# A change to a kernel

A Trainium2 kernel in raw Bass. Each change is traced through the code before it is run; then its result is given, and at the end why.

## The inputs

From the reference program:

~~~python
kernel_name = 'mk_decoder_preln_d2_seqx_r4_66f58d'
~~~

The reference program's inputs, by name, type and shape:

~~~text
x: float32 [8, 512, 256]
ctx_1024: float32 [8, 512, 256]
mask_BxS2_bf1: bool [8, 512]
L0_attn_q_w: float32 [256, 256]
L0_attn_q_b: float32 [256]
L0_attn_k_w: float32 [256, 256]
L0_attn_k_b: float32 [256]
L0_attn_v_w: float32 [256, 256]
L0_attn_v_b: float32 [256]
L0_attn_pk_w: float32 [256, 256]
L0_attn_pk_b: float32 [256]
L0_attn_pv_w: float32 [256, 256]
L0_attn_pv_b: float32 [256]
L0_xattn_W_q: float32 [256, 256]
L0_xattn_W_kv: float32 [256, 512]
L0_xattn_W_c: float32 [256, 256]
L0_ffn_w_gate: float32 [1024, 256]
L0_ffn_w_up: float32 [1024, 256]
L0_ffn_w_down: float32 [256, 1024]
L1_attn_W_qkv: float32 [256, 3072]
L1_attn_W_out: float32 [1024, 256]
L1_xattn_Wq: float32 [256, 256]
L1_xattn_bq: float32 [256]
L1_xattn_Wk: float32 [256, 256]
L1_xattn_bk: float32 [256]
L1_xattn_Wv: float32 [256, 256]
L1_xattn_bv: float32 [256]
L1_xattn_Wo: float32 [256, 256]
L1_xattn_bo: float32 [256]
L1_ffn_router_W: float32 [256, 8]
L1_ffn_router_b: float32 [8]
L1_ffn_W1: float32 [8, 256, 1024]
L1_ffn_b1: float32 [8, 1024]
L1_ffn_W2: float32 [8, 1024, 256]
L1_ffn_b2: float32 [8, 256]
~~~

## The kernel

This version passes the check below. Parts that the changes do not touch are left out, as marked.

~~~python
from contextlib import ExitStack
import math
import numpy as np
import concourse.bass as bass
from concourse import mybir
F32 = mybir.dt.float32
BF16 = mybir.dt.bfloat16
F32R = mybir.dt.float32r
I32 = mybir.dt.int32
U32 = mybir.dt.uint32
U8 = mybir.dt.uint8
ALU = mybir.AluOpType
ACT = mybir.ActivationFunctionType
AX = mybir.AxisListType
P = 128
B, T, C = 8, 512, 256
NT = T // P
KC = C // P
NX = B * NT
H = 16
# ... lines 21 to 24 left out
    def __init__(self, sem, per, before=0):
        self.sem, self.per, self.before = sem, per, before
# ... lines 27 to 37 left out
class Space:
    def __init__(self, nc, ctx, name):
        self.nc, self.ctx, self.name, self.sems = nc, ctx, name, []
    def sb(self, name, shape, dt=F32):
        return self.ctx.enter_context(self.nc.sbuf_tensor(f"{self.name}_{name}", shape, dt))
    def ps(self, name, shape, dt=F32):
        return self.ctx.enter_context(self.nc.psum_tensor(f"{self.name}_{name}", shape, dt))
    def sem(self, name):
        self.sems.append(self.ctx.enter_context(self.nc.semaphore(f"{self.name}_{name}")))
        return self.sems[-1]
# ... lines 48 to 57 left out
def spread_attention(nc, name, x_mem, consts, wq_d, wk_d, wv_d, wo_d, ctx_d, rope, mask_d):
    D, R, PAIRS, GROUPS = 16, 2, H // 2, H // 4
# ... lines 60 to 65 left out
    SLOTS, BANKS, PTS = 3, 2, 10
    ident = consts["ident"]
    scale = float(D) ** -0.5
    at = {}
# ... lines 70 to 116 left out
        for part in range(KC):
            start[("qk", 0, n, part)] = t + 0.1 * part
    for m, t in enumerate((-29.2, -28.5)):
        for part in range(2):
# ... lines 121 to 123 left out
    def in_order(kinds, when=lambda st: at[st]):
        return sorted((st for st in at if st[0] in kinds), key=when)
    def counted(steps):
        return {st: n + 1 for n, st in enumerate(steps)}
    def finishing(steps):
        return [st for st in steps if st[0] not in last_part or st[3] == last_part[st[0]]]
    RINGED = ("norm", "qk", "rot", "v", "turn", "back", "out", "mt")
    BY_ACT = ("norm", "qk", "v", "back", "value")
    ACT_DMA = [("stack", 0, 0, 3), ("mdma", 0, 0)]
    pe_steps = in_order(RINGED + ("max", "exact", "value"))
    nth_full = counted(finishing([st for st in pe_steps if st[0] in RINGED]))
# ... lines 135 to 143 left out
    for n, st in enumerate(pe_steps):
        if st[0] in ("max", "exact"):
# ... lines 146 to 154 left out
    for st in pe_steps:
        if st[0] in ("max", "exact"):
# ... lines 157 to 159 left out
    def soon(st, lag):
        return min(at[st] + lag, next_use.get(st, 1e9) - 0.01)
    act_steps = in_order(("exact", "htok", "high", "mt") + BY_ACT)
    act_steps = sorted(act_steps + ACT_DMA, key=lambda st: -28.95 if st[0] == "stack" else at[st])
    act_steps = [st for st in act_steps if st in finishing(act_steps) and (st[0] != "value" or st[3] == NT - 1)]
    dve_kinds = ("rot", "turn", "out", "mt")
    dve_steps = finishing(in_order(("max", "stat") + dve_kinds, lambda st: soon(st, 0.3) if st[0] in dve_kinds else at[st]))
    dve_steps = sorted(dve_steps + [("cosine", 0, 0), ("rope", 0, 0), ("init", 0, 0), ("cast", 0, 0)],
                       key=lambda st: soon(st, 0.3) if st[0] in dve_kinds else at[st])
    nth_act = counted([st for st in act_steps if st[0] in BY_ACT])
    nth_dve = counted([st for st in dve_steps if st[0] in dve_kinds])
# ... lines 171 to 173 left out
    pool_steps = in_order(("root", "rope", "mall"))
# ... lines 175 to 177 left out
    pt_slot, pt_freed, pt_free = {}, {}, [(n, None) for n in range(PTS)]
    for st in pe_steps:
# ... lines 180 to 185 left out
    with ExitStack() as ctx:
        s = Space(nc, ctx, name)
        h_tok = x_mem[:, 0:NT, :]
        hT, cT = s.sb("hT", [P, KC, T]), s.sb("cT", [P, 2, KC, T])
        wq, wk, wv, wo = (s.sb(n, [P, KC, H * D]) for n in ("wq", "wk", "wv", "wo"))
# ... lines 191 to 197 left out
        PT = s.sb("PT", [P, PTS, R, T])
        V = s.sb("V", [P, 2, NT, H, 2 * D])
        Oraw, O, OT = s.sb("Oraw", [P, 2, T]), s.sb("O", [P, NT, C]), s.sb("OT", [P, KC, T])
        rinv = s.sb("rinv", [P, NT, 4])
        stats, mv, rstd, half, eps = s.sb("stats", [P, NT, 6]), s.sb("mv", [P, NT, 2]), s.sb("rstd", [P, NT]), s.sb("half", [P, NT]), s.sb("eps", [P, NT])
# ... lines 203 to 208 left out
        s_early, s_ones, s_mask, s_wv, s_stack_act, s_mrow_act = (s.sem(n) for n in ("early", "ones", "mask", "wv_in", "stack_act", "mrow_act"))
        s_wk, s_wq, s_rot, s_m8, s_lows = (s.sem(n) for n in ("wk_in", "wq_in", "rot_in", "m8_in", "lows_in"))
        s_ctx = [s.sem(f"ctx{n}") for n in range(2)]
        s_stack, s_mrow = [s.sem(f"stack{g}") for g in range(GROUPS)], [s.sem(f"mrow{g}") for g in range(GROUPS)]
        s_full, s_act, s_dve = s.sem("full"), s.sem("by_act"), s.sem("by_dve")
        s_guarded, s_maxed, s_scored, s_exped, s_valued = (s.sem(n) for n in ("guarded", "maxed", "scored", "exped", "valued"))
        s_stat, s_root, s_htok, s_high, s_mhi, s_inv = (s.sem(n) for n in ("stat", "root", "htok", "high", "mhi", "inv"))
        s_rope, s_mall = s.sem("rope"), s.sem("mall")
# ... lines 217 to 232 left out
        def stack_dmas(eng, g, which, r, parts_of, sem):
            qk = g // 2 * 2 + which
# ... lines 235 to 246 left out
        def pe_program(pe):
# ... lines 248 to 263 left out
            for st in pe_steps:
# ... lines 265 to 339 left out
                elif kind == "qk":
                    kc, c = st[3], n // 2
# ... lines 342 to 435 left out
        def dve_program(dve):
            for st in dve_steps:
# ... lines 438 to 484 left out
                elif kind == "rope":
                    row, low = rows[:, n % 2, :], parts[:, n, 1, :]
# ... lines 487 to 508 left out
        def pool_program(pool):
# ... lines 510 to 515 left out
            for st in pool_steps:
# ... lines 517 to 531 left out
                else:
# ... lines 533 to 556 left out
                    pool.wait_ge(s_high, nth_high[("high", b, n)])
# ... lines 558 to 560 left out
                    pool.tensor_tensor(parts[:, n, 1, :], row, parts[:, n, 0, :].bitcast(F32), ALU.subtract).then_inc(s_rope, 1)
        def sp_program(sp):
            sp.dma_start(m8r[:, :], mask_d).then_inc(s_qmask, 16)
            sp.dma_start(wk[:, :, :], wk_d.rearrange("(k p) n -> p k n", p=P)).then_inc(s_wk, 16)
            sp.dma_start(cT[:, 0, :, :], ctx_d[0].rearrange("(k p) t -> p k t", p=P)).then_inc(s_ctx[0], 16)
# ... lines 566 to 569 left out
            sp.dma_start(wo[:, :, :], wo_d.rearrange("(k p) n -> p k n", p=P)).then_inc(s_load, 16)
# ... lines 571 to 577 left out
            for st in sp_steps:
                kind, b, n = st[:3]
                if kind == "ctx":
                    if b == 0:
                        continue
                    if b >= 2:
                        sp.wait_ge(s_full, max(nth_full[("v", b - 2, 1, 1)], nth_full[("qk", b - 2, 3, KC - 1)]))
                    sp.dma_start(cT[:, b % 2, :, :], ctx_d[b].rearrange("(k p) t -> p k t", p=P)).then_inc(s_ctx[b % 2], 16)
                elif kind == "stack":
                    g, (which, r) = n, ((1, 0), (1, 1), (0, 0), (0, 1))[st[3]]
                    if b and st[3] == 0:
                        sp.wait_ge(s_scored, nth_exact[("exact", b - 1, PER_G * g + PER_G - 1)])
                    if (b, g) == (0, 0):
                        for e in range(2):
                            if which and e == 0:
                                sp.wait_ge(s_high, nth_high[("high", b, which)])
# ... lines 594 to 605 left out
                elif kind == "mdma":
                    sp.wait_ge(s_dve, nth_dve[("mt", b, n)])
# ... lines 608 to 625 left out
def window_attention(nc, name, x_mem, consts, wq_d, wk_d, wv_d, wo_d, ctx_d, rope, bias_d):
    D, R, PAIRS, GROUPS = 16, 2, H // 2, H // 4
# ... lines 628 to 634 left out
    SLOTS, BANKS, PTS = 2, 4, 8
    ident, ident_bf = consts["ident"], consts["ident_bf"]
    scale = float(D) ** -0.5
    def unit(u):
        return u // PER_G * 2 + u % 2, u // 2 % 2
# ... lines 640 to 645 stand in the diff
        for i in range(NT):
            at[("stat", b, i)] = o - 35.4 + i
        at[("root", b, 0)] = o - 31.0
        at[("htok", b, 0)] = o - 29.0
        at[("norm", b, 0)] = o - 25.3
        at[("norm", b, 1)] = o - 23.2
        for n, t in zip(QK_ORDER, (-24.0, -20.0, -16.0, -12.0)):
            for part in range(KC):
                at[("qk", b, n, part)] = o + t + part + 0.5
            at[("rot", b, n)] = o + t + 2.5
# ... lines 656 to 661 stand in the diff
            at[("mt", b, g)] = o + PER_G * g - 3.8
            at[("mdma", b, g)] = o + PER_G * g - 3.0
# ... lines 664 to 666 left out
        for u in range(UNITS):
            at[("cover_exact", b, u)] = o + u
# ... lines 669 to 675 stand in the diff
            at[("back", b, c)] = o + t
        for m, t in enumerate((27.4, 31.4)):
            for part in range(2):
                at[("out", b, m, part)] = o + t + 0.3 * part
    start = {("root", 0, 0): -31.5, ("htok", 0, 0): -31.1, ("root", 1, 0): -31.0, ("htok", 1, 0): -28.3,
             ("init", 0, 0): -31.4, ("cosine", 0, 0): -29.65,
             ("rot", 0, 1): -29.5, ("rope", 0, 1): -29.6, ("high", 0, 1): -29.15,
             ("rot", 0, 0): -29.4, ("rope", 0, 0): -29.0, ("high", 0, 0): -29.0,
             ("rot", 0, 3): -28.2, ("rope", 0, 3): -28.0, ("high", 0, 3): -27.8,
             ("rot", 0, 2): -27.7, ("rope", 0, 2): -27.5, ("high", 0, 2): -26.5, ("cast", 0, 0): -28.9, ("bias", 0, 0): 2.0}
    for c in range(KC):
        start[("norm", 0, c)] = -30.9 + 0.1 * c
    for i in range(NT):
        start[("stat", 0, i)] = -40.0 + i
        start[("stat", 1, i)] = -31.2 + 0.05 * i
    for n, t in ((1, -30.0), (0, -29.8), (3, -28.8), (2, -28.0)):
        for part in range(KC):
            start[("qk", 0, n, part)] = t + 0.1 * part
    for m, t in enumerate((-29.2, -28.5)):
        for part in range(2):
            start[("v", 0, m, part)] = t + 0.1 * part
    at.update(start)
    last_part = {"qk": KC - 1, "v": 1, "out": 1}
    def in_order(kinds, when=lambda st: at[st]):
        return sorted((st for st in at if st[0] in kinds), key=when)
    def counted(steps):
        return {st: n + 1 for n, st in enumerate(steps)}
    def finishing(steps):
        return [st for st in steps if st[0] not in last_part or st[3] == last_part[st[0]]]
    RINGED = ("norm", "qk", "rot", "v", "turn", "back", "out", "mt", "fix")
    BY_ACT = ("norm", "qk", "v", "back", "value")
    ACT_DMA = [("stack", 0, 0, 3), ("mdma", 0, 0)]
    COVERS = ("cover_max", "cover_exact")
    pe_steps = in_order(RINGED + COVERS + ("max", "exact", "value"))
    nth_full = counted(finishing([st for st in pe_steps if st[0] in RINGED]))
    nth_max = counted([st for st in pe_steps if st[0] == "max"])
    nth_exact = counted([st for st in pe_steps if st[0] == "exact"])
    nth_value = counted([st for st in pe_steps if st[0] == "value"])
# ... lines 714 to 719 left out
    for n, st in enumerate(pe_steps):
        if st[0] in COVERS + ("max", "exact"):
            continue
        if first_part(st) == st:
            free = [k for k in range(BANKS) if holder[k] is None or done_part(holder[k]) in set(pe_steps[:n])]
            k = min(free, key=lambda k: used[k])
# ... lines 726 to 730 left out
    for st in pe_steps:
        if st[0] in COVERS:
            st = (st[0][6:],) + st[1:]
            slot[st] = len(seen) % SLOTS
            reused[st] = seen[-SLOTS] if len(seen) >= SLOTS else None
# ... lines 736 to 754 stand in the diff
    pt_slot, pt_freed, pt_free = {}, {}, [(n, None) for n in range(PTS)]
    for st in pe_steps:
        if st[0] == "exact":
            pt_slot[st], pt_freed[st] = pt_free.pop(0)
        elif st[0] == "value":
            _, b, g, k = st
            if k % 2:
                for p in range(2):
                    pt_free.append((pt_slot[("exact", b, PER_G * g + k // 2 * 2 + p)], st))
# ... lines 764 to 771 stand in the diff
        qs, ks = s.sb("qs", [P, PAIRS, T], F32R), s.sb("ks", [P, PAIRS, T], F32R)
        ones = s.sb("ones", [2, T], F32R)
        nmax = s.sb("nmax", [P, 2, 4, 2 * NT])
        mhi, mrow, lows = s.sb("mhi", [64, P], F32R), s.sb("mrow", [64, 2, P], F32R), s.sb("lows", [64, 1])
# ... lines 776 to 787 stand in the diff
        s_load, s_set, s_pad, s_ones, s_init = s.sem("load"), s.sem("set"), s.sem("pad"), s.sem("ones"), s.sem("init")
# ... lines 789 to 800 stand in the diff
            if (b, n) == (0, 0):
                eng.wait_ge(s_early, ROPE - short)
            else:
                eng.wait_ge(s_rope, ROPE * nth_rope[("rope", b, n)] - short)
# ... lines 805 to 813 left out
        def stack_dmas(eng, g, which, r, parts_of, sem):
            qk = g // 2 * 2 + which
            stack = (qs, ks)[which]
            pair = slice(2 * g, 2 * g + 2)
            from_ = slice(64 * (g % 2) + 32 * r, 64 * (g % 2) + 32 * r + 32)
            for j, e in enumerate((0, 0, 1) if which else (0, 1, 0)):
                if e not in parts_of:
                    continue
                eng.dma_start(stack[64 * r + j * D:64 * r + (j + 1) * D, pair, :].bitcast(F32), parts[from_, qk, e, :].bitcast(F32)).then_inc(sem, 16)
# ... lines 823 to 826 left out
                                  mrow[32 * e + 8 * r:32 * e + 8 * r + 8, g % 2, :].bitcast(F32)).then_inc(sem, 16)
        def pe_program(pe):
# ... lines 829 to 835 stand in the diff
                return W[:, bank[st], :]
            def free_slot(st):
# ... lines 838 to 844 left out
            for st in pe_steps:
                kind, b, n = st[:3]
                if kind in COVERS:
# ... lines 848 to 851 left out
                    for r in range(R):
                        rows_r = slice(HALF * r, HALF * r + HALF)
# ... lines 854 to 856 left out
                elif kind == "max":
# ... lines 858 to 862 left out
                    for i in range(2):
                        q0 = (2 * t + i) * P
                        k0 = max(q0 - P, 0)
                        for r in range(R):
                            rows_r = slice(HALF * r, HALF * r + QROWS)
# ... lines 868 to 870 left out
                elif kind == "exact":
# ... lines 872 to 900 left out
                elif kind == "value":
# ... lines 902 to 905 left out
                    if g == 0 and k % 2 == 0:
                        pe.wait_ge(s_act, nth_act[("v", b, k // 2, 1)])
                    pe.wait_ge(s_exped, nth_exact[("exact", b, PER_G * g + k // 2 * 2 + 1)])
                    q0, qn = k * P, min(2 * P, T - k * P)
                    from_ = 2 * P * (k % 2) + 2 * P - qn
                    for j in range(4):
                        p, r = j // 2, j % 2
                        m = pe.matmul(dst[32 * j:32 * j + 32, q0:q0 + qn], V[:, b % 2, k, 4 * g + j, :],
                                      PT[:, pt_slot[("exact", b, PER_G * g + k // 2 * 2 + p)], r, from_:from_ + qn],
                                      start=(k == 0), stop=(k == NT - 1), skip_group_check=True)
                    m.then_inc(s_valued, 1)
                elif kind == "turn":
                    dst = free_bank(st)
                    pe.wait_ge(s_act, nth_act[("value", b, n, NT - 1)])
# ... lines 920 to 922 left out
                elif kind == "back":
                    dst = free_bank(st)
                    pe.wait_ge(s_dve, nth_dve[("turn", b, 2 * n + 1)])
                    for i in range(NT):
                        m = pe.transpose(dst[:, i * P:(i + 1) * P], O[:, i, n * P:(n + 1) * P], ident)
                    m.then_inc(s_full, 1)
                elif kind == "out":
# ... lines 930 to 932 left out
                    if i == 0:
                        if b == 0:
                            pe.wait_ge(s_load, 16)
                        pe.wait_ge(s_act, nth_act[("back", b, KC - 1)])
                    for c in range(KC):
                        m = pe.matmul(dst[:, part * C:(part + 1) * C], OT[:, c, i * P:(i + 1) * P], wo[:, c, :],
# ... lines 939 to 945 left out
                        m = pe.transpose(dst[:, i * P:(i + 1) * P], h_tok[:, i, n * P:(n + 1) * P], ident)
                    m.then_inc(s_full, 1)
# ... lines 948 to 964 stand in the diff
                    dst = free_bank(st)
                    pe.wait_ge(s_act, nth_act[("qk", b, n, KC - 1)])
# ... lines 967 to 969 left out
                elif kind == "v":
                    part = st[3]
                    if b == 0:
# ... lines 973 to 987 stand in the diff
                if kind == "exact":
                    act.wait_ge(s_scored, nth_exact[st])
                    if pt_freed[st]:
# ... lines 991 to 996 stand in the diff
                    before = ("turn", b, n - 2) if n >= 2 else ("turn", b - 1, n + 2)
                    if before in nth_full:
                        act.wait_ge(s_full, nth_full[before])
                    act.copy(Oraw[:, n % 2, :], src).then_inc(s_act, 1)
                elif kind == "mt":
                    act.wait_ge(s_full, nth_full[st])
                    if nth_mhi[st] > 1:
                        act.wait_ge(s_dve, nth_dve[("mt", b, n - 1) if n else ("mt", b - 1, GROUPS - 1)])
                    act.copy(mhi[:, :], src[0:64, 0:P]).then_inc(s_mhi, 1)
                elif kind == "htok":
                    act.wait_ge(s_root, 4 * (b + 1))
                    if b:
                        act.wait_ge(s_full, nth_full[("norm", b - 1, KC - 1)])
                    for i in range(NT):
                        act.activation(h_tok[:, i, :], x_mem[:, NT + b * NT + i, :], ACT.Identity, bias=shift[:, i:i + 1],
                                       scale=rstd[:, i:i + 1]).then_inc(s_htok, 1)
                elif kind == "norm":
# ... lines 1014 to 1020 stand in the diff
                    if before in at:
                        roped(act, *before[1:])
# ... lines 1023 to 1027 left out
                    act.activation(rows[:, n % 2, :], src, ACT.Identity, bias=bqk[:, KC + c:KC + c + 1] if n % 2 else bqs[:, c:c + 1],
                                   scale=1.0 if n % 2 else scale).then_inc(s_act, 1)
                elif kind == "high":
# ... lines 1031 to 1034 left out
                    act.copy(parts[:, n, 0, :], rows[:, n % 2, :]).then_inc(s_high, 1)
                elif kind == "v":
                    act.wait_ge(s_full, nth_full[st])
                    if b >= 2:
                        act.wait_ge(s_valued, nth_value[("value", b - 2, GROUPS - 1, 2 * n + 1)])
                    act.copy(V[:, b % 2, 2 * n:2 * n + 2, :, 0:D], src.rearrange("p (i h d) -> p i h d", i=2, d=D)).then_inc(s_act, 1)
                elif kind == "stack":
                    act.wait_ge(s_high, nth_high[("high", b, 0)])
                    for r in range(R):
                        stack_dmas(act, 0, 0, r, (0,), s_stack_act)
                elif kind == "mdma":
                    act.wait_ge(s_dve, nth_dve[("mt", b, n)])
                    maxima_dmas(act, n, s_mrow_act)
                elif kind == "back":
                    act.wait_ge(s_full, nth_full[st])
                    if b:
                        act.wait_ge(s_full, nth_full[("out", b - 1, 1, 1)])
                    act.copy(OT[:, n, :], src).then_inc(s_act, 1)
        def dve_program(dve):
            for st in dve_steps:
                kind, b, n = st[:3]
                src = W[:, bank[first_part(st)], :] if first_part(st) in bank else None
                if kind == "max":
                    g = n // PER_G
                    before = ("mt", b, g - 2) if g >= 2 else ("mt", b - 1, g + 2)
                    if n % PER_G == 0 and before in nth_full:
                        dve.wait_ge(s_full, nth_full[before])
# ... lines 1062 to 1068 left out
                elif kind == "wide":
                    dve.wait_ge(s_bqk, 16)
                    dve.tensor_copy(bvs[:, :, :], bqk[:, 2 * KC:3 * KC].unsqueeze(2).to_broadcast([P, KC, P])).then_inc(s_wide, 1)
                elif kind == "fix":
# ... lines 1073 to 1078 stand in the diff
                    dve.bn_stats(stats[:, n, :], x_mem[:, NT + b * NT + n, :]).then_inc(s_stat, 1)
                    if n == NT - 1:
                        dve.wait_ge(s_stat, 2 * NT * b + NT)
# ... lines 1082 to 1089 left out
                elif kind == "mt":
# ... lines 1091 to 1096 left out
                    dve.scalar_tensor_tensor(out=mrow[:, n % 2, :], in0=mhi[:, :].bitcast(F32), scalar=lows[:, 0:1], in1=src[0:64, 0:P],
                                             op0=ALU.mult, op1=ALU.add).then_inc(s_dve, 1)
                elif kind == "rot":
                    if b == 0:
                        dve.wait_ge(s_rot, 48)
                    dve.wait_ge(s_full, nth_full[st])
                    before = ("rope", b, n - 2) if n >= 2 else ("rope", b - 1, n + 2)
                    if before in at:
                        roped(dve, *before[1:])
                    dve.tensor_tensor(rsin[:, n % 2, :], src, sin[:, :], ALU.mult).then_inc(s_dve, 1)
                elif kind == "cosine":
                    dve.wait_ge(s_rot, 48)
                    dve.wait_ge(s_act, nth_act[("qk", b, n, KC - 1)])
                    dve.tensor_tensor(parts[:, n, 1, :].bitcast(F32), rows[:, n % 2, :], cos[:, :], ALU.mult).then_inc(s_early, 1)
                elif kind == "rope":
                    row, low = rows[:, n % 2, :], parts[:, n, 1, :]
                    dve.wait_ge(s_early, 1)
                    dve.wait_ge(s_dve, nth_dve[("rot", b, n)])
                    dve.tensor_tensor(row, low.bitcast(F32), rsin[:, n % 2, :], ALU.add).then_inc(s_early, 1)
                    dve.wait_ge(s_early, 2)
                    dve.wait_ge(s_high, nth_high[("high", b, n)])
                    dve.wait_ge(s_early, ROPE - 1)
                    dve.tensor_tensor(low, row, parts[:, n, 0, :].bitcast(F32), ALU.subtract).then_inc(s_early, 1)
                elif kind == "turn":
                    dve.wait_ge(s_full, nth_full[st])
                    if b:
                        dve.wait_ge(s_full, nth_full[("back", b - 1, n // 2)])
                    if nth_turn[st] > 1:
                        dve.wait_ge(s_dve, nth_dve[("turn", b, n - 1) if n else ("turn", b - 1, GROUPS - 1)])
# ... lines 1126 to 1128 left out
                    dve.tensor_tensor(O[:, :, n * 4 * D:(n + 1) * 4 * D].rearrange("p i (j d) -> p i j d", d=D), src4[:, :, :, 0:D],
                                      rinv[:, :, :].unsqueeze(3).to_broadcast([P, NT, 4, D]), ALU.mult).then_inc(s_dve, 1)
                elif kind == "out":
                    dve.wait_ge(s_full, nth_full[st])
                    dve.wait_ge(s_bias, b + 1)
                    xt = x_mem[:, NT + b * NT + 2 * n:NT + b * NT + 2 * n + 2, :]
                    dve.tensor_tensor(xt, src.rearrange("p (i c) -> p i c", c=C), xt, ALU.add).then_inc(s_dve, 1)
        def pool_program(pool):
            for t, value in ((eps, EPS), (half, -0.5), (minus, -1.0)):
# ... lines 1138 to 1142 left out
            for st in pool_steps:
                kind, b, n = st[:3]
                if kind == "root":
# ... lines 1146 to 1149 left out
                    pool.wait_ge(s_root, 4 * b + 1)
                    pool.tensor_tensor(rstd[:, :], rstd[:, :], half[:, :], ALU.pow).then_inc(s_root, 1)
                    pool.wait_ge(s_root, 4 * b + 2)
# ... lines 1153 to 1158 stand in the diff
                    xt = x_mem[:, NT + b * NT:NT + (b + 1) * NT, :]
                    pool.tensor_tensor(xt, xt, bo[:, :].unsqueeze(1).to_broadcast([P, NT, C]), ALU.add).then_inc(s_bias, 1)
                else:
# ... lines 1162 to 1164 left out
                    pool.wait_ge(s_act, nth_act[("qk", b, n, KC - 1)])
                    if (b, n) == (0, 1):
                        turned = parts[:, n, 1, :].bitcast(F32)
                    else:
                        turned = row
                        pool.wait_ge(s_dve, nth_dve[("rot", b, n)])
                    pool.tensor_tensor(turned, row, cos[:, :], ALU.mult).then_inc(s_rope, 1)
                    pool.wait_ge(s_rope, base + 1)
                    if (b, n) == (0, 1):
                        pool.wait_ge(s_dve, nth_dve[("rot", b, n)])
                    pool.tensor_tensor(row, turned, rsin[:, n % 2, :], ALU.add).then_inc(s_rope, 1)
                    pool.wait_ge(s_rope, base + 2)
                    pool.wait_ge(s_high, nth_high[("high", b, n)])
                    if b:
                        for g in (n // 2 * 2, n // 2 * 2 + 1):
# ... lines 1180 to 1187 stand in the diff
            sp.dma_start(band32, consts["window_band"]).then_inc(s_band, 16)
            sp.dma_start(lows[:, :], consts["lows_d"]).then_inc(s_lows, 16)
            sp.dma_start(bo[:, :], bias_d[1].unsqueeze(0).partition_broadcast(P)).then_inc(s_bo, 16)
            sp.dma_start(wo[:, :, :], wo_d.rearrange("(k p) n -> p k n", p=P)).then_inc(s_load, 16)
# ... lines 1192 to 1195 left out
            for st in sp_steps:
                kind, b, n = st[:3]
                if kind == "ctx":
# ... lines 1199 to 1206 stand in the diff
                        sp.wait_ge(s_scored, nth_exact[("exact", b - 1, PER_G * g + PER_G - 1)])
                    if (b, g) == (0, 0):
                        for e in range(2):
                            if which and e == 0:
                                sp.wait_ge(s_high, nth_high[("high", b, which)])
# ... lines 1212 to 1219 left out
                elif kind == "mdma":
                    sp.wait_ge(s_dve, nth_dve[("mt", b, n)])
# ... lines 1222 to 1239 left out
class SelfBuffers:
    def __init__(self, s):
        self.high = [s.sb(n, [P, KC, H * 64], F32R) for n in ("wq", "wk", "wv")]
        self.low = [s.sb(n, [P, KC, H * 64], F32R) for n in ("wq_lo", "wk_lo", "wv_lo")]
        self.wo = s.sb("wo", [P, H * 64 // P, C])
        self.hT_hi, self.hT_lo = s.sb("hT_hi", [P, KC, T], F32R), s.sb("hT_lo", [P, KC, T], F32R)
        self.nmax, self.ones_r, self.ones = s.sb("nmax", [P, NT, P]), s.sb("ones_r", [P, P], F32R), s.sb("ones", [P, 64])
        self.half, self.eps, self.minus = (s.sb(n, [P, NT]) for n in ("half", "eps", "minus"))
def self_attention(nc, x_mem, consts, buffers):
    D = 64
# ... lines 1250 to 1297 left out
    RINGED = ("q", "k", "v", "norm", "mt", "sum", "out")
    def drained_by(kind):
        return "act" if kind in ("v", "mt") else "dve"
    counted = {"ring": lambda kind: kind in RINGED,
# ... lines 1302 to 1304 left out
    for kind in ("exact", "max", "av", "sum"):
        counted[kind] = lambda k, kind=kind: k == kind
# ... lines 1307 to 1319 left out
    BANKS = 3
    with ExitStack() as ctx:
        s = Space(nc, ctx, "self1")
        h_tok = x_mem[:, 0:NT, :]
        (wq, wk, wv), (wq_lo, wk_lo, wv_lo), wo = buffers.high, buffers.low, buffers.wo
        hT_hi, hT_lo, nmax, ones_r, ones = buffers.hT_hi, buffers.hT_lo, buffers.nmax, buffers.ones_r, buffers.ones
        half, eps, minus = buffers.half, buffers.eps, buffers.minus
# ... lines 1327 to 1329 left out
        PT = s.sb("PT", [P, NT, 2, T])
        U = s.sb("U", [P, 2, 2, T])
        Oraw, rcp = s.sb("Oraw", [P, 2, T]), s.sb("rcp", [P, T])
        OT = s.sb("OT", [P, NC, T])
# ... lines 1334 to 1581 left out
    def __init__(self, s, tensor, banks, steps, drained_by, before=None, start=(), banks_of=None):
        self.tensor, self.banks, self.steps = tensor, banks, steps
        self.before = before or self
# ... lines 1585 to 1589 left out
        for st, e in zip(steps, self.who):
# ... lines 1591 to 1615 left out
    def wait_full(self, eng, it, st, iterations=0):
        self.full.wait(eng, it, self.place[st] + 1 + iterations * self.full.per)
    def wait_drained(self, eng, it, st, iterations=0):
# ... lines 1619 to 1621 left out
BAND = LOOKBACK + P
GONE = -3e38
def band_attention(nc, x_mem, consts, a):
# ... lines 1625 to 1641 left out
    with ExitStack() as ctx:
# ... lines 1643 to 1647 left out
        hT_hi, hT_lo = s.sb("hT_hi", [P, KC, T], F32R), s.sb("hT_lo", [P, KC, T], F32R)
        b3, b3s, bvv = s.sb("b3", [P, 3 * KC]), s.sb("b3s", [P, KC]), s.sb("bvv", [P, 2 * C])
        table = s.sb("table", [P, 4 * BAND + 2 * P + 1])
        h_tok, hT = s.sb("h_tok", [P, NT, C]), s.sb("hT", [P, KC, T])
# ... lines 1652 to 1654 left out
        bias = table[:, 0:2 * BAND].rearrange("p (n k) -> p n k", n=2)
# ... lines 1656 to 1662 left out
        E = s.sb("E", [P, NT, BAND])
# ... lines 1664 to 1667 left out
        half, eps = s.sb("half", [P, NT]), s.sb("eps", [P, NT])
# ... lines 1669 to 1680 left out
        s_stat = Loop(s.sem("stat"), 2 * NT, 2 * NT)
# ... lines 1682 to 1736 left out
        def tensor_steps(pe, b, order, ring):
            for kind, n in order:
                if kind == "proj":
                    if n == 0:
                        ring.wait_drained(pe, b, ("norm", KC - 1), -1)
                    dst, cols = ring.free_bank(pe, b, (kind, n)), slice(n * P, (n + 1) * P)
# ... lines 1743 to 1754 left out
                elif kind == "v":
                    dst, cols = ring.free_bank(pe, b, (kind, n)), slice(n * P, (n + 1) * P)
# ... lines 1757 to 1965 left out
INNER = 1024
FC = INNER // P
def ternary_ffn(nc, x_mem, consts, a, following):
    ident = consts["ident"]
    KEEP = 4
    with ExitStack() as ctx:
# ... lines 1972 to 1974 left out
        wq = {n: s.sb("wq_" + n, [P, 2 * INNER], BF16) for n in names}
        part, mean, winv = s.sb("part", [P, 3]), s.sb("mean", [P, 3]), s.sb("winv", [P, 3])
        ones, magic, minus = s.sb("ones", [P, P]), s.sb("magic", [P, 1]), s.sb("minus", [P, 1])
        half, eps = s.sb("half", [P, NT]), s.sb("eps", [P, NT])
# ... lines 1979 to 1991 left out
        D, X = s.ps("D", [P, 512]), s.ps("X", [P, 512])
# ... lines 1993 to 1997 left out
        s_stat, s_root, s_h0, s_h, s_sx, s_fgu = (s.sem(n) for n in ("stat", "root", "h0", "h", "sx", "fgu"))
# ... lines 1999 to 2003 left out
        s_raw, s_wo, s_high, s_low, s_fset = s.sem("raw"), s.sem("wo"), s.sem("high"), s.sem("low"), s.sem("following_set")
        s_nturned, s_nhigh, s_nlow = s.sem("next_turned"), s.sem("next_high"), s.sem("next_low")
        raw = sized[:, :].rearrange("p (k n) -> p k n", k=KC)
# ... lines 2007 to 2012 left out
        with nc.Block() as block:
# ... lines 2014 to 2170 left out
            def _(dve):
# ... lines 2172 to 2177 left out
                def stat(n, tiles):
# ... lines 2179 to 2281 left out
            def _(pool):
                def root(n):
# ... lines 2284 to 2305 left out
                def split(n, k):
                    high, low = following.high[n], following.low[n]
# ... lines 2308 to 2345 left out
SLOTS = NX + EXPERTS - 1
# ... lines 2347 to 2364 left out
        at = NT * XROW
# ... lines 2366 to 2406 left out
def route(s, x_rows, consts, a, m):
    ident, sorted_rows = consts["ident"], consts["sorted_rows"]
    E, G = EXPERTS, len(GROUPS)
    MOST, N_SLOTS = max(t1 - t0 for t0, t1 in GROUPS), SLOTS + AHEAD
    stats, mv = s.sb("stats", [P, NX, 6]), s.sb("mv", [P, NX, 2])
    half, eps, minus = s.sb("half", [P, MOST]), s.sb("eps", [P, MOST]), s.sb("minus", [P, MOST])
    h, hT = m.route_h, m.route_hT
# ... lines 2414 to 2424 left out
    offset, limit, step_, wide = s.sb("offset", [P, E]), s.sb("limit", [P, E]), s.sb("step", [P, E]), s.sb("wide", [P, E, E])
# ... lines 2426 to 2447 left out
    def pool_program(pool):
        def root(g):
# ... lines 2450 to 2475 left out
    def dve_program(dve):
# ... lines 2477 to 2481 left out
        def stat(g):
# ... lines 2483 to 2609 left out
    def act_program(act):
# ... lines 2611 to 2619 left out
        def copy(m):
            act.wait_ge(s_turned, m + 1)
            if m >= 2:
                act.wait_ge(s_logit, 2 * m - 2)
            act.copy(hT[:, m % 2, :], TR[:, m % 2, :]).then_inc(s_copied, 1)
# ... lines 2625 to 2646 left out
def experts(s, consts, a, out, m):
# ... lines 2648 to 2655 left out
    s_turned, s_moved, s_first, s_act, s_dve, s_second, s_y = (s.sem(n) for n in ("turned_x", "moved", "first", "by_act", "by_dve", "second", "y"))
# ... lines 2657 to 2889 left out
def rotation_tables():
    D = C // H
# ... lines 2892 to 2899 left out
    half = D // 2
# ... lines 2901 to 2908 left out
def spread_order():
    D = C // H
# ... lines 2911 to 2986 left out
~~~

## The check

Each version is built for the chip and then run in the instruction-level simulator with its race detector on. The run must end, and the outputs must be finite and agree with the reference within bounds. A version can fail by a data race, a semaphore race, a deadlock, NaN or inf, wrong values, a read of memory that it has not written, or a refusal by the build. The simulator fills memory that was never written with NaN and refuses most reads of bytes that still belong to an earlier tile.

## Change 1, to the kernel above

~~~diff
--- before.py
+++ after.py
@@ -640,6 +640,8 @@
     at = {}
     at[("wide", 0, 0)] = -7.5
     at[("fix", 0, 0)] = -2.5
+    at[("w_hi", 0, 0)] = -20.0
+    at[("w_lo", 0, 0)] = -19.5
     for b in range(B):
         o = UNITS * b
         at[("ctx", b, 0)] = o - 36.0
@@ -656,6 +658,9 @@
             at[("rope", b, n)] = o + t + 3.0
             at[("high", b, n)] = o + t + 5.0
         at[("bias", b, 0)] = o - 8.0
+        if b:
+            at[("ctx_hi", b, 0)] = o - 28.3
+            at[("ctx_lo", b, 0)] = o - 27.9
         for g in range(GROUPS):
             for s4 in range(4):
                 at[("stack", b, g, s4)] = o + PER_G * g - 12.7 + 0.6 * s4
@@ -669,7 +674,7 @@
             at[("cover_max", b, u)] = o + u - LEAD + 0.02
             at[("exact", b, u)] = o + u + 0.04
             at[("max", b, u)] = o + u - LEAD + 0.06
-        for m, t in enumerate((-13.0, -9.0)):
+        for m, t in enumerate((-15.2, -13.4)):
             for part in range(2):
                 at[("v", b, m, part)] = o + t + 0.4 + 0.3 * part
         for c, t in enumerate((18.7, 26.7)):
@@ -736,19 +741,20 @@
             seen.append(st)
     def soon(st, lag):
         return min(at[st] + lag, next_use.get(st, 1e9) - 0.01)
-    act_steps = in_order(("exact", "htok", "high", "mt") + BY_ACT)
+    act_steps = in_order(("exact", "htok", "high", "mt", "ctx_hi", "w_hi") + BY_ACT)
     act_steps = sorted(act_steps + ACT_DMA, key=lambda st: -28.95 if st[0] == "stack" else at[st])
     act_steps = [st for st in act_steps if st in finishing(act_steps) and (st[0] != "value" or st[3] == NT - 1)]
     dve_kinds = ("rot", "turn", "out", "mt", "fix")
-    dve_steps = finishing(in_order(("max", "stat", "wide") + dve_kinds, lambda st: soon(st, 0.3) if st[0] in dve_kinds else at[st]))
+    dve_steps = finishing(in_order(("max", "stat", "wide", "norm") + dve_kinds, lambda st: soon(st, 0.3) if st[0] in dve_kinds else at[st]))
+    dve_steps = [st for st in dve_steps if st[:2] != ("norm", 0)]
     dve_steps = sorted(dve_steps + [("cosine", 0, 0), ("rope", 0, 0), ("init", 0, 0), ("cast", 0, 0)],
-                       key=lambda st: soon(st, 0.3) if st[0] in dve_kinds else at[st])
+                       key=lambda st: soon(st, 0.3) if st[0] in dve_kinds + ("norm",) else at[st])
     nth_act = counted([st for st in act_steps if st[0] in BY_ACT])
-    nth_dve = counted([st for st in dve_steps if st[0] in dve_kinds])
+    nth_dve = counted([st for st in dve_steps if st[0] in dve_kinds + ("norm",)])
     nth_high = counted([st for st in act_steps if st[0] == "high"])
     nth_mhi = counted([st for st in act_steps if st[0] == "mt"])
     nth_turn = counted([st for st in dve_steps if st[0] == "turn"])
-    pool_steps = in_order(("root", "rope", "bias"))
+    pool_steps = in_order(("root", "rope", "bias", "ctx_lo", "w_lo"))
     pool_steps.remove(("rope", 0, 0))
     nth_rope = counted([st for st in pool_steps if st[0] == "rope"])
     sp_steps = [st for st in in_order(("ctx", "stack", "mdma")) if st not in ACT_DMA + [("stack", 0, 0, 1)]]
@@ -764,8 +770,11 @@
     with ExitStack() as ctx:
         s = Space(nc, ctx, name)
         h_tok = x_mem[:, 0:NT, :]
-        hT, cT = s.sb("hT", [P, KC, T]), s.sb("cT", [P, 2, KC, T])
-        wq, wk, wv, wo = (s.sb(n, [P, KC, H * D]) for n in ("wq", "wk", "wv", "wo"))
+        hT_hi, hT_lo, cT_hi, cT_lo = (s.sb(n, sh, F32R) for n, sh in (("hT_hi", [P, KC, T]), ("hT_lo", [P, KC, T]),
+                                                                      ("cT_hi", [P, KC, T]), ("cT_lo", [P, KC, T])))
+        high = [s.sb(n, [P, KC, H * D], F32R) for n in ("wq_hi", "wk_hi", "wv_hi")]
+        low = [s.sb(n, [P, KC, H * D], F32R) for n in ("wq_lo", "wk_lo", "wv_lo")]
+        cT, wo = s.sb("cT", [P, KC, T]), s.sb("wo", [P, KC, H * D])
         cos, sin, turnm = s.sb("cos", [P, T]), s.sb("sin", [P, T]), s.sb("turnm", [P, P])
         rows, rsin = s.sb("rows", [P, 2, T]), s.sb("rsin", [P, 2, T])
         parts = s.sb("parts", [P, NQK, 2, T], F32R)
@@ -776,12 +785,15 @@
         PT = s.sb("PT", [P, PTS, R, T])
         V = s.sb("V", [P, 2, NT, H, 2 * D])
         Oraw, O, OT = s.sb("Oraw", [P, 2, T]), s.sb("O", [P, NT, C]), s.sb("OT", [P, KC, T])
+        hT0 = O[:, :, :].rearrange("p i c -> p (i c)").rearrange("p (k t) -> p k t", k=KC)
         rinv = s.sb("rinv", [P, NT, 4])
         stats, mv, rstd, half, eps = s.sb("stats", [P, NT, 6]), s.sb("mv", [P, NT, 2]), s.sb("rstd", [P, NT]), s.sb("half", [P, NT]), s.sb("eps", [P, NT])
         minus, shift = s.sb("minus", [P, NT]), s.sb("shift", [P, NT])
         bqk, bqs = s.sb("bqk", [P, 3 * KC]), s.sb("bqs", [P, KC])
         bvs, bo = s.sb("bvs", [P, KC, P]), s.sb("bo", [P, C])
         band = s.sb("band", [P, 2, 4, 2 * P], BF16)
+        raw = PT[:, PTS - 2:PTS, :, :].rearrange("p s r t -> p (s r t)")
+        wq, wk, wv = (raw[:, n * KC * C:(n + 1) * KC * C].rearrange("p (k n) -> p k n", k=KC) for n in range(3))
         band32 = PT[:, 0:2, :, :].rearrange("p h r (i c) -> p h (r i) c", i=2)
         S = s.ps("S", [P, SLOTS, R, 512])
         W = s.ps("W", [P, BANKS, 512])
@@ -789,12 +801,12 @@
         s_early, s_wv, s_stack_act, s_mrow_act = (s.sem(n) for n in ("early", "wv_in", "stack_act", "mrow_act"))
         s_wk, s_wq, s_rot, s_lows, s_bqk, s_bo = (s.sem(n) for n in ("wk_in", "wq_in", "rot_in", "lows_in", "bqk_in", "bo_in"))
         s_band, s_cast, s_bqs, s_wide, s_bias = s.sem("band_in"), s.sem("cast"), s.sem("bqs"), s.sem("wide"), s.sem("bias")
-        s_ctx = [s.sem(f"ctx{n}") for n in range(2)]
+        s_ctx = s.sem("ctx")
         s_stack, s_mrow = [s.sem(f"stack{g}") for g in range(GROUPS)], [s.sem(f"mrow{g}") for g in range(GROUPS)]
         s_full, s_act, s_dve = s.sem("full"), s.sem("by_act"), s.sem("by_dve")
         s_guarded, s_maxed, s_scored, s_exped, s_valued = (s.sem(n) for n in ("guarded", "maxed", "scored", "exped", "valued"))
         s_stat, s_root, s_htok, s_high, s_mhi, s_inv = (s.sem(n) for n in ("stat", "root", "htok", "high", "mhi", "inv"))
-        s_rope = s.sem("rope")
+        s_rope, s_ctx_hi, s_ctx_lo, s_w_hi, s_w_lo = (s.sem(n) for n in ("rope", "ctx_hi", "ctx_lo", "w_hi", "w_lo"))
         NDMA, FEWER = 12 * 16, 0
         ROPE = 3
         def roped(eng, b, n, short=0):
@@ -829,7 +841,7 @@
             def free_bank(st):
                 before = emptied[st]
                 if before:
-                    if before[0] in BY_ACT:
+                    if before[0] in BY_ACT and before not in nth_dve:
                         pe.wait_ge(s_act, nth_act[before])
                     else:
                         pe.wait_ge(s_dve, nth_dve[before])
@@ -948,17 +960,30 @@
                 elif kind == "qk":
                     kc, c = st[3], n // 2
                     dst = free_bank(st) if kc == 0 else W[:, bank[first_part(st)], :]
-                    if n % 2:
-                        if b == 0:
+                    cols = slice(c * P, (c + 1) * P)
+                    if b == 0:
+                        if n % 2:
                             pe.wait_ge(s_wk, 16)
-                        pe.wait_ge(s_ctx[b % 2], 16 * (b // 2 + 1))
-                        w, src = wk, cT[:, b % 2, kc, :]
+                            pe.wait_ge(s_ctx, 16)
+                            w, src = wk, cT[:, kc, :]
+                        else:
+                            pe.wait_ge(s_wq, 16)
+                            pe.wait_ge(s_act, nth_act[("norm", b, KC - 1)])
+                            w, src = wq, hT0[:, kc, :]
+                        m = pe.matmul(dst, w[:, kc, cols], src, start=(kc == 0), stop=(kc == KC - 1))
                     else:
-                        if b == 0:
-                            pe.wait_ge(s_wq, 16)
-                        pe.wait_ge(s_act, nth_act[("norm", b, KC - 1)])
-                        w, src = wq, hT[:, kc, :]
-                    m = pe.matmul(dst, w[:, kc, c * P:(c + 1) * P], src, start=(kc == 0), stop=(kc == KC - 1))
+                        if b == 1:
+                            pe.wait_ge(s_w_lo, 3)
+                        if n % 2:
+                            pe.wait_ge(s_ctx_lo, b)
+                            hi, lo = cT_hi[:, kc, :], cT_lo[:, kc, :]
+                        else:
+                            pe.wait_ge(s_dve, nth_dve[("norm", b, KC - 1)])
+                            hi, lo = hT_hi[:, kc, :], hT_lo[:, kc, :]
+                        w_hi, w_lo = high[n % 2][:, kc, cols], low[n % 2][:, kc, cols]
+                        pe.matmul(dst, w_hi, hi, start=(kc == 0), stop=False)
+                        pe.matmul(dst, w_hi, lo, start=False, stop=False)
+                        m = pe.matmul(dst, w_lo, hi, start=False, stop=(kc == KC - 1))
                     if kc == KC - 1:
                         m.then_inc(s_full, 1)
                 elif kind == "rot":
@@ -973,15 +998,22 @@
                         pe.wait_ge(s_wv, 16)
                     dst = free_bank(st) if part == 0 else W[:, bank[first_part(st)], :]
                     i = 2 * n + part
+                    if b:
+                        pe.wait_ge(s_ctx_lo, b)
                     for kc in range(KC):
-                        m = pe.matmul(dst[:, part * C:(part + 1) * C], cT[:, b % 2, kc, i * P:(i + 1) * P], wv[:, kc, :],
-                                      start=(kc == 0), stop=(kc == KC - 1))
+                        half, rows_i = dst[:, part * C:(part + 1) * C], slice(i * P, (i + 1) * P)
+                        if b == 0:
+                            m = pe.matmul(half, cT[:, kc, rows_i], wv[:, kc, :], start=(kc == 0), stop=(kc == KC - 1))
+                        else:
+                            pe.matmul(half, cT_hi[:, kc, rows_i], high[2][:, kc, :], start=(kc == 0), stop=False)
+                            pe.matmul(half, cT_hi[:, kc, rows_i], low[2][:, kc, :], start=False, stop=False)
+                            m = pe.matmul(half, cT_lo[:, kc, rows_i], high[2][:, kc, :], start=False, stop=(kc == KC - 1))
                     if part == 1:
                         m.then_inc(s_full, 1)
         act_qk = [st for st in act_steps if st[0] == "qk"]
         def act_program(act):
-            act.dma_start(wq[:, :, :], wq_d.rearrange("(k p) n -> p k n", p=P)).then_inc(s_wq, 16)
-            act.dma_start(wv[:, :, :], wv_d.rearrange("(k p) n -> p k n", p=P)).then_inc(s_wv, 16)
+            act.dma_start(wq, wq_d.rearrange("(k p) n -> p k n", p=P)).then_inc(s_wq, 16)
+            act.dma_start(wv, wv_d.rearrange("(k p) n -> p k n", p=P)).then_inc(s_wv, 16)
             for st in act_steps:
                 kind, b, n = st[:3]
                 src = W[:, bank[first_part(st)], :] if first_part(st) in bank else None
@@ -991,6 +1023,8 @@
                         act.wait_ge(s_valued, nth_value[pt_freed[st]])
                     else:
                         act.wait_ge(s_cast, 1)
+                        if pt_slot[st] >= PTS - 2:
+                            act.wait_ge(s_w_lo, 3)
                     act.activation(PT[:, pt_slot[st], :, :], S[:, slot[st], :, :], ACT.Exp).then_inc(s_exped, 1)
                 elif kind == "value":
                     act.wait_ge(s_valued, nth_value[st])
@@ -1014,7 +1048,15 @@
                     act.wait_ge(s_full, nth_full[st])
                     if b:
                         act.wait_ge(s_full, nth_full[("qk", b - 1, 2, KC - 1)])
-                    act.copy(hT[:, n, :], src).then_inc(s_act, 1)
+                    act.copy((hT_hi if b else hT0)[:, n, :], src).then_inc(s_act, 1)
+                elif kind == "ctx_hi":
+                    act.wait_ge(s_ctx, 16 * (b + 1))
+                    act.wait_ge(s_full, max(nth_full[("v", b - 1, 1, 1)], nth_full[("qk", b - 1, 3, KC - 1)]))
+                    act.copy(cT_hi[:, :, :], cT[:, :, :]).then_inc(s_ctx_hi, 1)
+                elif kind == "w_hi":
+                    act.wait_ge(s_full, max(nth_full[("v", 0, 1, 1)], nth_full[("qk", 0, 2, KC - 1)]))
+                    for t, of in zip(high, (wq, wk, wv)):
+                        act.copy(t[:, :, :], of).then_inc(s_w_hi, 1)
                 elif kind == "qk":
                     act.wait_ge(s_full, nth_full[st])
                     before = ("rope", b, n - 2) if n >= 2 else ("rope", b - 1, n + 2)
@@ -1073,6 +1115,9 @@
                     dve.wait_ge(s_full, nth_full[st])
                     dve.wait_ge(s_bo, 16)
                     dve.tensor_tensor(bo[:, :], src[:, 0:C], bo[:, :], ALU.add).then_inc(s_dve, 1)
+                elif kind == "norm":
+                    dve.wait_ge(s_act, nth_act[st])
+                    dve.tensor_tensor(hT_lo[:, n, :], src, hT_hi[:, n, :].bitcast(F32), ALU.subtract).then_inc(s_dve, 1)
                 elif kind == "stat":
                     if b and n == 0:
                         dve.wait_ge(s_root, 4 * b)
@@ -1153,6 +1198,13 @@
                     pool.tensor_tensor(shift[:, :], mv[:, :, 0], rstd[:, :], ALU.mult).then_inc(s_root, 1)
                     pool.wait_ge(s_root, 4 * b + 3)
                     pool.tensor_tensor(shift[:, :], shift[:, :], minus[:, :], ALU.mult).then_inc(s_root, 1)
+                elif kind == "ctx_lo":
+                    pool.wait_ge(s_ctx_hi, b)
+                    pool.tensor_tensor(cT_lo[:, :, :], cT[:, :, :], cT_hi[:, :, :].bitcast(F32), ALU.subtract).then_inc(s_ctx_lo, 1)
+                elif kind == "w_lo":
+                    pool.wait_ge(s_w_hi, 3)
+                    for t, of, hi in zip(low, (wq, wk, wv), high):
+                        pool.tensor_tensor(t[:, :, :], of, hi[:, :, :].bitcast(F32), ALU.subtract).then_inc(s_w_lo, 1)
                 elif kind == "bias":
                     pool.wait_ge(s_htok, NT * (b + 1))
                     pool.wait_ge(s_dve, nth_dve[("fix", 0, 0)])
@@ -1180,8 +1232,8 @@
                             stacked(pool, b - 1, g)
                     pool.tensor_tensor(parts[:, n, 1, :], row, parts[:, n, 0, :].bitcast(F32), ALU.subtract).then_inc(s_rope, 1)
         def sp_program(sp):
-            sp.dma_start(wk[:, :, :], wk_d.rearrange("(k p) n -> p k n", p=P)).then_inc(s_wk, 16)
-            sp.dma_start(cT[:, 0, :, :], ctx_d[0].rearrange("(k p) t -> p k t", p=P)).then_inc(s_ctx[0], 16)
+            sp.dma_start(wk, wk_d.rearrange("(k p) n -> p k n", p=P)).then_inc(s_wk, 16)
+            sp.dma_start(cT[:, :, :], ctx_d[0].rearrange("(k p) t -> p k t", p=P)).then_inc(s_ctx, 16)
             sp.dma_start(bqk[:, :], bias_d[0]).then_inc(s_bqk, 16)
             for t, d in zip((turnm, sin, cos), rope[::-1]):
                 sp.dma_start(t[:, :], d).then_inc(s_rot, 16)
@@ -1199,8 +1251,10 @@
                     if b == 0:
                         continue
                     if b >= 2:
-                        sp.wait_ge(s_full, max(nth_full[("v", b - 2, 1, 1)], nth_full[("qk", b - 2, 3, KC - 1)]))
-                    sp.dma_start(cT[:, b % 2, :, :], ctx_d[b].rearrange("(k p) t -> p k t", p=P)).then_inc(s_ctx[b % 2], 16)
+                        sp.wait_ge(s_ctx_lo, b - 1)
+                    else:
+                        sp.wait_ge(s_full, max(nth_full[("v", 0, 1, 1)], nth_full[("qk", 0, 3, KC - 1)]))
+                    sp.dma_start(cT[:, :, :], ctx_d[b].rearrange("(k p) t -> p k t", p=P)).then_inc(s_ctx, 16)
                 elif kind == "stack":
                     g, (which, r) = n, ((1, 0), (1, 1), (0, 0), (0, 1))[st[3]]
                     if b and st[3] == 0:
~~~

### Trace

1. The hunks in order.
 - Times: new `w_hi` -20.0, `w_lo` -19.5, and for b>0 `ctx_hi` o-28.3, `ctx_lo` o-27.9. The `v` bases move from -13.0/-9.0 to -15.2/-13.4.
 - Step lists: ACT gains `ctx_hi`, `w_hi`; DVE gains `norm` for b>0, counted in `nth_dve`; Pool gains `ctx_lo`, `w_lo`.
 - Buffers: `hT`, double `cT` and float weights become `hT_hi/lo`, `cT_hi/lo`, `high`, `low` (F32R) and a single `cT`. `hT0` aliases `O`; raw weights alias PT slots 6 and 7.
 - Semaphores: `s_ctx` becomes one; `s_ctx_hi`, `s_ctx_lo`, `s_w_hi`, `s_w_lo` are new.
 - PE: `free_bank` may wait on `s_dve` for norm; `qk` and `v` use three F32R products for b>0.
 - ACT, DVE, Pool, SP: the bodies of the new steps, a wait for PT slots 6 and 7, and the new ctx DMA gating.

2. Names. `half, rows_i = ...` makes `half` local to `pe_program`; Pool's `half` tile in `ALU.pow` is another scope. `row, low = ...` makes `low` local to `dve_program`, whose norm branch uses only `hT_lo`. Pool's printed lines write `parts[:, n, 1, :]` directly and do not bind `low`. The three-way generator is unpacked once, so `wq, wk, wv` can be zipped repeatedly.

3. Views. `raw` has 2*2*512 = 2048 elements; three weights take 3*2*256 = 1536. `band32` lies on slots 0 and 1, so it is disjoint. `O` holds 4*256 = 1024 elements and `hT0` needs 2*512 = 1024.

4. Space, bytes per partition. hi/lo tiles 16384, weights 12288, `cT` 4096, `wo` 2048: 34816. cos/sin/turnm 4608, rows and rsin 8192, parts (four n) 16384, qs/ks 32768, ones 2048, nmax and the maxima rows about 1796: 100612. PT 32768, V 16384, Oraw/O/OT 12288, small tiles about 304, bvs and bo 2048, band 4096: 168500. `x_mem` needs at least 36 tiles of 1024, 36864: 205364. The identities add 768: 206132. The Trainium skill gives about 208 KiB usable, leaving about 6,700. Remaining constants stand in lines left out, so the total is not fully closed, but the printed part fits.

5. Can an exp overwrite raw weights still in use? The first exp into slots 6 or 7 runs `act.wait_ge(s_w_lo, 3)`. Pool increments once after each of three subtractions, and starts after `s_w_hi` reaches 3, after ACT's reads. ACT's `w_hi` waits for the later of `v(0,1,1)` at -28.4 and `qk(0,2,1)` at -27.9, after PE's other raw reads (`qk(0,3)` ends at -28.7). PE had waited `s_wk`, `s_wq`, `s_wv`. Closed.

6. Can `turn` overwrite `hT0` early? DVE's turn waits `s_full` at its own PE transpose, later than all batch-0 `qk`. The Trainium skill states that matmuls complete in program order. Closed.

7. Single `cT`. For b=1 SP waits for `v(0,1,1)` and `qk(0,3)`, the last float readers. For b=2 it waits `s_ctx_lo` 1, and that subtraction waited `s_ctx_hi` 1, so ACT's copy is done as well. For b=7 it waits 6. Each DMA starts after the preceding one's 16 increments were observed, so `16 * (b + 1)` cannot be met by a mixture: b=1 gives 32, b=7 gives 128. `s_ctx` is thus safe with one semaphore.

8. Single `cT_hi`. ACT's copy for b waits for `v(b-1,1,1)` and `qk(b-1,3)`. The former is now at o-16-12.7 = o-28.7, before the copy at o-28.3; under the old base it would have been near o-24.3, which explains the move. If `QK_ORDER` follows the start order 1,0,3,2, `qk(b-1,3)` ends at o-30.5; the definition is left out. Pool's `cT_lo` write inherits that order through `s_ctx_hi`. PE at b waits `s_ctx_lo` b. Closed for memory.

9. First F32R weight use. `qk(1,1)` at about -7.5 precedes `v(1,0)` at 1.2, and it waits `s_w_lo` 3; that covers `high` through Pool's wait on `s_w_hi`. Closed.

10. Norm. ACT writes `hT_hi` and increments `s_act`; DVE waits `nth_act[st]`, then subtracts from the same PSUM bank, so the two reads are ordered. `free_bank` picks `s_dve` since ("norm", b, c) with b>0 is in `nth_dve`. Batch 0 stays on `s_act`. DVE's overwrite of `hT_lo` follows ACT's wait on `qk(b-1,2)`. PE waits `s_dve` for c=1, which covers c=0 by DVE order. DVE's slot, `at`+0.3 or just before the next use, is after ACT's. Closed.

11. Operands. The DVE subtraction has one PSUM input, which the Trainium skill allows; Pool's new steps touch SBUF only. Each bank group starts at `kc == 0` and ends with `w_lo` times `hi` at the last kc. In `v`, part 1's start clears has_written bits but not part 0's finished data. The omitted lo*lo term is tiny. Closed.

12. Does the earlier `v` make ACT wait on a later PE step? ACT's `v` waits `value(b-2, 3, 2n+1)`. With 16 units per batch (inferred from the four-unit group spacing), `v(b,0)` drains at 17.5 and `v(b,1)` at 19.3, counted from batch b-2's origin; formerly 19.7 and 23.7. The exps feeding those values, units 12 to 15, are earlier in ACT order. While ACT waits, PE can go on until the two S slots need a later exp: about 19.0 for k=1 and 21.0 for k=3. A value placed after those would give a cycle; one before merely stalls. The `value` times stand in lines 664 to 666, left out. PT has eight slots, which bounds k=1 below 20.04 and k=3 below 22.04. That does not decide it.

13. Other new waits, by schedule time: `w_hi` -20.0 after -27.9, `w_lo` -19.5, `ctx_hi` after `v`, `ctx_lo` after `ctx_hi`, `qk(b,1)` at o-23.5 after `ctx_lo` at o-27.9, ctx DMA at o-36 after `ctx_lo(b-1)` at o-43.9. Each points backward, so no cycle arises there.

14. Weighing. No printed line yields a race, stale bytes, wrong counts or an illegal operand. The riskiest new access is the exp into the raw-weight slots, closed by `act.wait_ge(s_w_lo, 3)`. The open risks are deadlock through step 12's unseen value times and, less, space. The forecast is a pass, with deadlock as the likeliest alternative.

Verdict before the run: it passes the check (chance of passing: 66 in 100).

### Result

The version passed the check. It also gave the right result on a Trainium2 chip.

## Why change 1 passed

A near version deadlocked:

~~~text
DeadlockException: Deadlock detected!
simulate(): machine quiescent with 41 timeline(s) still parked — deadlock:
  core 0 I-14265: parked on SemWait { wait: SyncWait { sync_type: semaphore, id: 120, ant_name: Some("cross1_exped"), wait_mode: sem_ge_imm, wait_value: Some(1), wait_reg: None }, receive_overhead_ns: 29 }
  core 0 I-1
~~~

From that version to this one:

~~~diff
--- before.py
+++ after.py
@@ -660,6 +660,6 @@
         at[("bias", b, 0)] = o - 8.0
         if b:
-            at[("ctx_hi", b, 0)] = o - 32.0
-            at[("ctx_lo", b, 0)] = o - 31.6
+            at[("ctx_hi", b, 0)] = o - 28.3
+            at[("ctx_lo", b, 0)] = o - 27.9
         for g in range(GROUPS):
             for s4 in range(4):
@@ -675,5 +675,5 @@
             at[("exact", b, u)] = o + u + 0.04
             at[("max", b, u)] = o + u - LEAD + 0.06
-        for m, t in enumerate((-13.0, -9.0)):
+        for m, t in enumerate((-15.2, -13.4)):
             for part in range(2):
                 at[("v", b, m, part)] = o + t + 0.4 + 0.3 * part
~~~

The fragile place is ACT's new `ctx_hi`, placed ahead of later exps in one in-order program. It runs `act.wait_ge(s_full, max(nth_full[("v", b - 1, 1, 1)], nth_full[("qk", b - 1, 3, KC - 1)]))`, so PE must reach those products without needing any exp that follows `ctx_hi` on ACT.

With 16 units per batch (inferred, `UNITS` is not printed), take b=2. Here `ctx_hi` stands at 32-28.3 = 3.7 and `v(1,1,1)` at 16-13.4+0.4+0.3 = 3.3. The wait points backward in the schedule.

In the near version `ctx_hi(2)` stood at 32-32.0 = 0.0, before `exact(0,0)` at 0.04, while `v(1,1,1)` stood at 16-9.0+0.7 = 7.7. ACT therefore parked before its first exp. The message shows a wait on `cross1_exped` for value 1, the first exp's increment. That waiter is likely PE reusing a score slot, since the message names no engine and the body of `free_slot` is left out.

The deciding rule comes from the code: a wait in an engine's program must name a step that the other engine reaches without this engine's later work. The move of `v` to -15.2 and -13.4, with `ctx_hi` at o-28.3, meets it. The passing kernel before the change had no `ctx_hi`; its double `cT` left the reuse wait, on the products of batch `b - 2`, to SP.

The trace in hindsight. Step 8 decided it: it sets `v(b-1,1,1)` at o-28.7 against the copy at o-28.3, finds o-24.3 under the old base, and names that as the reason for the move. It recorded this mainly as a memory order; step 13 draws the absence of a cycle. One detail of step 11 is wrong: only `qk` for b>0 ends with `w_lo` times `hi`, while `v` for b>0 ends with `cT_lo` times `high[2]` and batch 0 keeps one product; the conclusion does not change. Steps 8, 9 and 13 leaned on `QK_ORDER`, steps 8, 9, 12 and 13 on the unprinted unit count, and step 12 on the unprinted `value` times. The run settles step 12's open deadlock doubt and step 4's unclosed space sum for this version.

To carry over. When a double buffer becomes a single one and its reuse wait moves onto an engine that also feeds the buffer's reader, compare schedule times for a middle batch: the awaited step must come before any step needing that engine's later work.
